# A change to a kernel

A Trainium2 kernel in Tile for eight cores. Each change is traced through the code before it is run; then its result is given, and at the end why.

## The inputs

From the reference program:

~~~python
kernel_name = 'mk_flamingo_gated_d1_seqx_r4_2eb7bf'
~~~

The reference program's inputs, by name, type and shape, before any split over the cores:

~~~text
x: bfloat16 [16, 256, 512]
ctx_2048: bfloat16 [16, 256, 512]
g_xattn: bfloat16 [1]
g_ffn: bfloat16 [1]
L0_xattn_Wq: bfloat16 [512, 2048]
L0_xattn_Wk: bfloat16 [512, 2048]
L0_xattn_Wv: bfloat16 [512, 2048]
L0_xattn_Wo: bfloat16 [2048, 512]
L0_ffn_w_gate: bfloat16 [2048, 512]
L0_ffn_w_up: bfloat16 [2048, 512]
L0_ffn_w_down: bfloat16 [512, 2048]
L0_ffn_ln_weight: bfloat16 [2048]
~~~

## The kernel

This version passes the check below.

~~~python
import numpy as np
import concourse.bass as bass
import concourse.tile as tile
from concourse import mybir
from concourse.replica_groups import get_cc_xor_peer_info
F32 = mybir.dt.float32
BF16 = mybir.dt.bfloat16
ACT = mybir.ActivationFunctionType
ALU = mybir.AluOpType
AX = mybir.AxisListType
CORES = ("core_a", "core_b", "hbm")
GROUPS = [list(range(8))]
MAGIC = 12582912.0
LN_EPS = 1e-5
Q_EPS = 1e-5
RMS_EPS = 1e-6
P = 128
D = 512
COLS = [[(0, 512)], [(0, 512)], [(0, 256), (256, 512)], [(0, 256), (256, 512)]]
KT = 4
H = 16
HG = 4
NG = 4
NT = 4
I = 2048
R_LO = 1e-10
R_HI = 1e10
SCALE = 1.0 / float(np.sqrt(128.0))
LAT = 0.15
PE, DVE, POOL, ACTE = mybir.EngineType.PE, mybir.EngineType.DVE, mybir.EngineType.Pool, mybir.EngineType.Activation
class Op:
    def __init__(self, name, opts, deps, bufs, emit):
        self.name, self.opts, self.deps, self.bufs, self.emit = name, opts, deps, bufs, emit
        self.start = self.end = self.eng = None
        self.lst = 0.0
        self.succ = []
def plan(ops, sequence, caps, held):
    by = {o.name: o for o in ops}
    for o in ops:
        for d in o.deps:
            by[d].succ.append(o)
    t, due = 0.0, {}
    for n in sequence:
        due[n] = t
        t += by[n].opts[0][1]
    order, seen = [], set()
    def visit(o):
        if o.name not in seen:
            seen.add(o.name)
            for n in o.succ:
                visit(n)
            order.append(o)
    for o in ops:
        visit(o)
    users = {}
    for o in order:
        o.lst = min([due.get(o.name, t + 2.0)] + [n.lst - LAT - o.opts[0][1] for n in o.succ])
        for b in o.bufs:
            users.setdefault(b, []).append(o)
    ring, taken, out = {}, set(held), []
    for b in held:
        ring.setdefault(b[0], []).append(b)
    busy = {}
    todo = sorted(ops, key=lambda o: o.lst)
    def ready(o):
        before = [by[d] for d in o.deps]
        for b in o.bufs:
            r = ring.setdefault(b[0], [])
            if b not in taken and len(r) >= caps[b[0]]:
                before += users[r[-caps[b[0]]]]
        if any(p.start is None for p in before):
            return None
        return max([p.end + LAT for p in before], default=0.0)
    while todo:
        cand = {}
        for o in todo:
            at = ready(o)
            if at is not None:
                for e, d in o.opts:
                    begin = max(at, busy.get(e, 0.0))
                    cand.setdefault(e, []).append((begin, o.lst, begin + d, o, e))
        best = []
        for l in cand.values():
            soon = min(c[0] for c in l) + 0.05
            best.append(min((c for c in l if c[0] <= soon), key=lambda c: c[1]))
        o_begin, _, o_end, o, e = min(best, key=lambda c: (round(c[0], 6), c[2]))
        o.start, o.end, o.eng = o_begin, o_end, e
        busy[e] = o_end
        for b in o.bufs:
            if b not in taken:
                taken.add(b)
                ring[b[0]].append(b)
        todo.remove(o)
        out.append(o)
    return out
def input_shard_spec():
    return {
        "x": (CORES, None, None),
        "ctx_2048": (CORES, None, None),
        "L0_ffn_w_gate": (CORES, None),
        "L0_ffn_w_up": (CORES, None),
        "L0_ffn_w_down": (None, CORES),
    }
def kernel(tc, ins, outs):
    nc = tc.nc
    out = outs[0]
    from contextlib import ExitStack
    with ExitStack() as es:
        es.enter_context(nc.allow_low_precision(reason="bf16 matmul operands"))
        es.enter_context(nc.allow_non_contiguous_dma(reason="weight layouts"))
        pool = lambda name, bufs=1, **k: es.enter_context(tc.tile_pool(name=name, bufs=bufs, **k))
        cst = pool("cst")
        act = pool("act")
        wts = pool("wts")
        sml = pool("sml", bufs=4)
        es_a = ExitStack()
        pool_a = lambda name, bufs=1, **k: es_a.enter_context(tc.tile_pool(name=name, bufs=bufs, **k))
        aact = pool_a("aact")
        awts = pool_a("awts", bufs=2)
        qkv = pool_a("qkv", bufs=2)
        wrk = pool_a("wrk", bufs=2)
        ps = pool("ps", bufs=2, space=bass.MemoryType.PSUM)
        ctx_n = aact.tile([P, NT, D], BF16, name="ctx_n")
        ctx_src = ins["ctx_2048"][:, :, :].rearrange("b (s p) d -> p (b s) d", p=P)
        for t in range(NT):
            nc.sync.dma_start(out=ctx_n[:, t, :], in_=ctx_src[:, t, :])
        x_n = act.tile([P, NT, D], BF16, name="x_n")
        ident = cst.tile([P, P], BF16, name="ident")
        nc.gpsimd.memset(ident[:], 1.0)
        nc.gpsimd.affine_select(out=ident[:], in_=ident[:], pattern=[[-1, P]], compare_op=ALU.is_equal, fill=0.0, base=0, channel_multiplier=1)
        wq, wk, wv = [], [], []
        def load_w(lst, key, g, eng):
            t = awts.tile([P, KT, 512], BF16, name=f"{key}_{g}", tag=key)
            eng.dma_start(out=t[:], in_=ins[key][:, g * 512:(g + 1) * 512].rearrange("(k p) n -> p k n", p=P))
            lst.append(t)
        wk.append(awts.tile([P, KT, 512], BF16, name="L0_xattn_Wk_0", tag="L0_xattn_Wk"))
        for j in range(2):
            nc.sync.dma_start(out=wk[0][:, :, j * 256:(j + 1) * 256], in_=ins["L0_xattn_Wk"][:, j * 256:(j + 1) * 256].rearrange("(k p) n -> p k n", p=P))
        x_src = ins["x"][:, :, :].rearrange("b (s p) d -> p (b s) d", p=P)
        for b in range(2):
            nc.sync.dma_start(out=x_n[:, 2 * b:2 * b + 2, :], in_=x_src[:, 2 * b:2 * b + 2, :])
        load_w(wv, "L0_xattn_Wv", 0, nc.sync)
        load_w(wq, "L0_xattn_Wq", 0, nc.sync)
        wg_s = wrk.tile([P, 3, 1024], BF16, name="w_shard", bufs=1)
        nc.sync.dma_start(out=wg_s[:, 0, :].rearrange("p (a h) -> p a h", a=2), in_=ins["L0_ffn_w_gate"][:, :].rearrange("(a p) h -> p a h", p=P))
        nc.sync.dma_start(out=wg_s[:, 1, :].rearrange("p (a h) -> p a h", a=2), in_=ins["L0_ffn_w_up"][:, :].rearrange("(a p) h -> p a h", p=P))
        nc.sync.dma_start(out=wg_s[:, 2, :].rearrange("p (a i) -> p a i", a=4), in_=ins["L0_ffn_w_down"][:, :].rearrange("(a p) i -> p a i", p=P))
        for g in range(1, NG):
            load_w(wk, "L0_xattn_Wk", g, nc.sync)
            load_w(wq, "L0_xattn_Wq", g, nc.sync)
            load_w(wv, "L0_xattn_Wv", g, nc.sync)
        wo = wts.tile([P, H, D], BF16, name="wo")
        nc.sync.dma_start(out=wo[:], in_=ins["L0_xattn_Wo"][:, :].rearrange("(k p) n -> p k n", p=P))
        lnw = cst.tile([P, I], BF16, name="lnw")
        nc.sync.dma_start(out=lnw[:], in_=ins["L0_ffn_ln_weight"][:].partition_broadcast(P))
        gb = cst.tile([P, 2], BF16, name="gb")
        nc.sync.dma_start(out=gb[:, 0:1], in_=ins["g_xattn"][:].partition_broadcast(P))
        nc.sync.dma_start(out=gb[:, 1:2], in_=ins["g_ffn"][:].partition_broadcast(P))
        ones_b = cst.tile([P, 1], BF16, name="ones_b")
        nc.gpsimd.memset(ones_b[:], 1.0)
        ones_f = cst.tile([P, P], F32, name="ones_f")
        nc.gpsimd.memset(ones_f[:], 1.0)
        nhalf = cst.tile([P, 4], F32, name="nhalf")
        nc.gpsimd.memset(nhalf[:], -0.5)
        magic = cst.tile([P, 1], F32, name="magic")
        nc.gpsimd.memset(magic[:], MAGIC)
        tg = cst.tile([P, 2], F32, name="tg")
        nc.scalar.activation(tg[:], gb[:], ACT.Tanh)
        def rsqrt(dst, var, eps, n):
            nc.gpsimd.tensor_scalar(dst, var, eps, None, op0=ALU.add)
            nc.gpsimd.tensor_tensor(out=dst, in0=dst, in1=nhalf[:, :n], op=ALU.pow)
        warm = cst.tile([P, 512], BF16, name="warm")
        nc.vector.memset(warm[:], 0.0)
        def warm_up(n):
            pw = ps.tile([P, 512], F32, name="sc", tag="sc")
            for _ in range(n):
                nc.tensor.matmul(pw[:], warm[:, 0:P], warm[:], start=True, stop=True)
        ctxT = act.tile([P, KT, 512], BF16, name="ctxT")
        xnT = act.tile([P, KT, 512], BF16, name="xnT")
        def transpose_rows(src, dst, t, eng=None):
            pt = ps.tile([P, 1024], BF16, name="tp", tag="tp")
            for k in range(KT):
                nc.tensor.transpose(pt[:, k * P:(k + 1) * P], src[:, k * P:(k + 1) * P], ident[:])
            if eng is nc.scalar:
                nc.scalar.copy(dst[:, :, t * P:(t + 1) * P], pt[:, :512].rearrange("p (k n) -> p k n", k=KT))
            else:
                nc.vector.tensor_copy(dst[:, :, t * P:(t + 1) * P], pt[:, :512].rearrange("p (k n) -> p k n", k=KT))
        def proj_T(w, src, dst, hh, eng, tag="mm"):
            pm = ps.tile([P, 512], F32, name="mm", tag=tag)
            for k in range(KT):
                nc.tensor.matmul(pm[:], w[:, k, hh * P:(hh + 1) * P], src[:, k, :], start=(k == 0), stop=(k == KT - 1))
            if eng is nc.scalar:
                nc.scalar.copy(dst[:, hh, :], pm[:])
            else:
                nc.vector.tensor_copy(dst[:, hh, :], pm[:])
        def proj_V(w, dst, t, eng, tag="mm"):
            pm = ps.tile([P, 512], F32, name="mm", tag=tag)
            for k in range(KT):
                nc.tensor.matmul(pm[:], ctxT[:, k, t * P:(t + 1) * P], w[:, k, :], start=(k == 0), stop=(k == KT - 1))
            if eng is nc.scalar:
                nc.scalar.copy(dst[:, t, :, 0:P], pm[:].rearrange("p (h n) -> p h n", h=HG))
            else:
                nc.vector.tensor_copy(dst[:, t, :, 0:P], pm[:].rearrange("p (h n) -> p h n", h=HG))
        def group_tiles():
            kT = qkv.tile([P, HG, 512], BF16, name="kT")
            qT = qkv.tile([P, HG, 512], BF16, name="qT")
            vN = qkv.tile([P, NT, HG, 130], BF16, name="vN")
            nc.gpsimd.memset(vN[:, :, :, P:P + 2], 1.0)
            return kT, qT, vN
        cur = group_tiles()
        mv = sml.tile([P, NT, 2], F32, name="mv", bufs=1)
        rs1 = sml.tile([P, NT], F32, name="rs1", bufs=1)
        def ln1_stats(t):
            st = sml.tile([P, 6], F32, name="bnst")
            nc.vector.bn_stats(st[:], x_n[:, t, :])
            nc.vector.bn_aggr(mv[:, t, :], st[:])
        xns = []
        def ln1_apply(t):
            xn = wrk.tile([P, D], BF16, name="xn", bufs=NT)
            nc.vector.tensor_scalar(xn[:], x_n[:, t, :], mv[:, t, 0:1], rs1[:, t:t + 1], op0=ALU.subtract, op1=ALU.mult)
            xns.append(xn)
        with tc.manual_schedule(engines={PE, DVE, ACTE}):
            warm_up(4)
            for t in range(NT):
                transpose_rows(ctx_n[:, t, :], ctxT, t, nc.scalar if t % 2 else nc.vector)
            warm_up(2)
            for hh in range(HG):
                proj_T(wk[0], ctxT, cur[0], hh, nc.scalar)
            for b in range(2):
                for t in (2 * b, 2 * b + 1):
                    ln1_stats(t)
                rsqrt(rs1[:, 2 * b:2 * b + 2], mv[:, 2 * b:2 * b + 2, 1], LN_EPS, 2)
                if b:
                    for t in range(2):
                        ln1_apply(t)
            proj_V(wv[0], cur[2], 0, nc.scalar)
            for t in range(2, NT):
                ln1_apply(t)
            for t in range(NT):
                transpose_rows(xns[t][:], xnT, t)
                if t < 3:
                    proj_V(wv[0], cur[2], t + 1, nc.scalar)
            for hh in range(HG):
                proj_T(wq[0], xnT, cur[1], hh, nc.vector if hh % 2 else nc.scalar)
        oT = act.tile([P, H, 512], BF16, name="oT")
        rz = act.tile([P, H, 2, 2], F32, name="rz")
        def scores(tiles, hh):
            kT, qT, vN = tiles
            res = []
            for b in range(2):
                pscore = ps.tile([P, 2, 256], F32, name="sc", tag="sc")
                for kt in range(2):
                    c = b * 256 + kt * P
                    nc.tensor.matmul(pscore[:, kt, :], kT[:, hh, c:c + P], qT[:, hh, b * 256:(b + 1) * 256], start=True, stop=True)
                pr = wrk.tile([P, 2, 256], BF16, name="pr", bufs=4)
                nc.scalar.activation(pr[:], pscore[:], ACT.Exp, scale=SCALE)
                res.append(pr)
            return res
        def attend(tiles, h, hh, prs, pl=None):
            vN = tiles[2]
            on = (pl or wrk).tile([P, 2, 2, P], BF16, name="on", bufs=3)
            for b in range(2):
                pav = ps.tile([P, 2, 256], F32, name="av", tag="av")
                for qt in range(2):
                    for kt in range(2):
                        nc.tensor.matmul(pav[:, qt, 0:P + 1], prs[b][:, kt, qt * P:(qt + 1) * P], vN[:, b * 2 + kt, hh, 0:P + 1], start=(kt == 0), stop=(kt == 1))
                nc.vector.reciprocal(rz[:, h, b, :], pav[:, :, P])
                nc.vector.tensor_tensor(out=on[:, b, :, :], in0=pav[:, :, 0:P], in1=rz[:, h, b, :].unsqueeze(2).to_broadcast([P, 2, P]), op=ALU.mult)
            return on
        def o_transpose(h, on):
            pt = ps.tile([P, 1024], BF16, name="tp", tag="tp")
            for b in range(2):
                for qt in range(2):
                    nc.tensor.transpose(pt[:, (b * 2 + qt) * P:(b * 2 + qt + 1) * P], on[:, b, qt, :], ident[:])
            nc.vector.tensor_copy(oT[:, h, :], pt[:, 0:512])
        wsum = sml.tile([P, 4], F32, name="wsum", bufs=1)
        wsum_all = cst.tile([P, 8, 4], F32, name="wsum_all")
        wffn = wts.tile([P, 8, 3072], BF16, name="wffn")
        wmine = wrk.tile([P, 3072], BF16, name="wmine", bufs=1)
        wm = cst.tile([P, 4], F32, name="wm")
        def ffn_sums():
            nc.gpsimd.memset(wsum[:], 0.0)
            for j in range(3):
                tc.keep_in_program_order(nc.vector.tensor_reduce(wsum[:, j:j + 1], wg_s[:, j, :], axis=AX.X, op=ALU.add, apply_absolute_value=True))
            with tc.collective(replica_groups=GROUPS, shared_outs=[wsum_all[:]], sems=1) as cc:
                (recv,) = cc.sems
                inc = cc.remote_dma_broadcast_einops(wsum_all[:], wsum[:], remote_sem=recv, repeat="R p f -> S p R f")
                cc.wait_inc(recv, inc, acquire=[wsum_all[:]])
        def ffn_quant():
            pm = ps.tile([P, 512], F32, name="mm", tag="mm")
            nc.tensor.matmul(pm[:, 0:32], ones_f[:], wsum_all[:].rearrange("p r f -> p (r f)"), start=True, stop=True)
            nc.vector.tensor_reduce(wm[:], pm[:, 0:32].rearrange("p (r f) -> p f r", f=4), axis=AX.X, op=ALU.add)
            nc.vector.tensor_scalar(wm[:], wm[:], 1.0 / (I * D), Q_EPS, op0=ALU.mult, op1=ALU.max)
            ws = sml.tile([P, 4], F32, name="ws", bufs=1)
            nc.vector.reciprocal(ws[:], wm[:])
            for j in range(3):
                a = wrk.tile([P, 1024], BF16, name="qa", bufs=1)
                b = wrk.tile([P, 1024], BF16, name="qb", bufs=1)
                tq = wrk.tile([P, 1024], BF16, name="tq", bufs=2)
                nc.vector.tensor_scalar(a[:], wg_s[:, j, :], ws[:, j:j + 1], 0.5, op0=ALU.mult, op1=ALU.is_gt)
                nc.vector.tensor_scalar(b[:], wg_s[:, j, :], ws[:, j:j + 1], -0.5, op0=ALU.mult, op1=ALU.is_lt)
                nc.vector.tensor_tensor(out=tq[:], in0=a[:], in1=b[:], op=ALU.subtract)
                pt = ps.tile([P, 1024], BF16, name="tp", tag="tp")
                if j < 2:
                    for r in range(2):
                        for k in range(KT):
                            nc.tensor.transpose(pt[:, k * 256 + r * P:k * 256 + (r + 1) * P], tq[:, r * 512 + k * P:r * 512 + (k + 1) * P], ident[:])
                else:
                    for it in range(2):
                        for k in range(KT):
                            nc.tensor.transpose(pt[:, it * 512 + k * P:it * 512 + (k + 1) * P], tq[:, k * 256 + it * P:k * 256 + (it + 1) * P], ident[:])
                nc.vector.tensor_copy(wmine[:, j * 1024:(j + 1) * 1024], pt[:])
            with tc.collective(replica_groups=GROUPS, shared_outs=[wffn[:]], sems=1) as cc:
                (recv,) = cc.sems
                inc = cc.remote_dma_broadcast_einops(wffn[:], wmine[:], remote_sem=recv, repeat="R p f -> S p R f")
                cc.wait_inc(recv, inc, acquire=[wffn[:]])
        def wo_mm(pm, t, h0=0, h1=H):
            for h in range(h0, h1):
                nc.tensor.matmul(pm[:], oT[:, h, t * P:(t + 1) * P], wo[:, h, :], start=(h == 0), stop=(h == H - 1))
        pwo = []
        pend_av = None
        pend_ot = None
        for g in range(NG):
            nxt = group_tiles() if g + 1 < NG else None
            for hh in range(HG):
                h = g * HG + hh
                prs = scores(cur, hh)
                if nxt is not None:
                    proj_T(wk[g + 1], ctxT, nxt[0], hh, nc.scalar)
                if pend_av is not None:
                    on = attend(*pend_av)
                    if pend_ot is not None:
                        o_transpose(*pend_ot)
                    pend_ot = (pend_av[1], on)
                pend_av = (cur, h, hh, prs)
                if nxt is not None:
                    proj_T(wq[g + 1], xnT, nxt[1], hh, nc.scalar)
                    proj_V(wv[g + 1], nxt[2], hh, nc.vector)
                else:
                    if hh == 2:
                        pwo += [ps.tile([P, 512], F32, name="mm", tag="mm") for _ in range(2)]
                        wo_mm(pwo[0], 0, 0, 4)
            if g == 0:
                ffn_sums()
            if g == 1:
                ffn_quant()
            cur = nxt
        on = attend(*pend_av)
        chk = sml.tile([P, 64], F32, name="chk", bufs=1)
        cnt = sml.tile([P, 1], F32, name="cnt", bufs=1)
        rzf = rz[:].rearrange("p h b q -> p (h b q)")
        nc.vector.tensor_scalar(chk[:], rzf, R_LO, None, op0=ALU.is_gt)
        nc.vector.scalar_tensor_tensor(chk[:], rzf, R_HI, chk[:], op0=ALU.is_lt, op1=ALU.mult, accum_out=cnt[:])
        o_transpose(*pend_ot)
        wo_mm(pwo[1], 1, 0, 8)
        o_transpose(pend_av[1], on)
        pc = ps.tile([P, 512], F32, name="sc", tag="sc")
        nc.tensor.matmul(pc[:, 0:1], ones_f[:], cnt[:], start=True, stop=True)
        unsafe = sml.tile([P, 1], mybir.dt.int32, name="unsafe", bufs=1)
        nc.vector.tensor_scalar(unsafe[:], pc[:, 0:1], P * 64 - 0.5, None, op0=ALU.is_lt)
        wo_mm(pwo[1], 1, 8, H)
        wo_mm(pwo[0], 0, 4, H)
        es_a.close()
        wrk = pool("wrk2", bufs=2, reuse_waits="tile")
        x1 = act.tile([P, NT, D], F32, name="x1")
        sg = cst.tile([P, NT], F32, name="sg")
        cu = cst.tile([P, NT], F32, name="cu")
        cu2 = cst.tile([P, NT], F32, name="cu2")
        dsc = cst.tile([P, 1], F32, name="dsc")
        nc.vector.tensor_scalar(dsc[:], wm[:, 2:3], tg[:, 1:2], 1.0 / 127.0, op0=ALU.mult, op1=ALU.mult)
        xqT = act.tile([P, KT, 512], BF16, name="xqT")
        def exact_attention():
            with tc.tile_pool(name="slow", bufs=1) as sp:
                for g in range(NG):
                    kT = sp.tile([P, HG, 512], BF16, name="s_kT")
                    qT = sp.tile([P, HG, 512], BF16, name="s_qT")
                    vN = sp.tile([P, NT, HG, 130], BF16, name="s_vN")
                    nc.vector.memset(vN[:, :, :, P:P + 2], 1.0)
                    for key in ("L0_xattn_Wk", "L0_xattn_Wq", "L0_xattn_Wv"):
                        w = sp.tile([P, KT, 512], BF16, name="s_w")
                        nc.sync.dma_start(out=w[:], in_=ins[key][:, g * 512:(g + 1) * 512].rearrange("(k p) n -> p k n", p=P))
                        for hh in range(HG):
                            if key == "L0_xattn_Wk":
                                proj_T(w, ctxT, kT, hh, nc.scalar, "av")
                            elif key == "L0_xattn_Wq":
                                proj_T(w, xnT, qT, hh, nc.vector, "av")
                            else:
                                proj_V(w, vN, hh, nc.vector, "av")
                    for hh in range(HG):
                        prs = []
                        for b in range(2):
                            pscore = ps.tile([P, 2, 256], F32, name="sc", tag="sc")
                            for qt in range(2):
                                c = b * 256 + qt * P
                                nc.tensor.matmul(pscore[:, qt, :], qT[:, hh, c:c + P], kT[:, hh, b * 256:(b + 1) * 256], start=True, stop=True)
                            nb = sml.tile([P, 2], F32, name="nb")
                            nc.vector.tensor_reduce(nb[:], pscore[:], axis=AX.X, op=ALU.max)
                            nc.vector.tensor_scalar(nb[:], nb[:], -SCALE, None, op0=ALU.mult)
                            pq = sp.tile([P, 2, 256], BF16, name="s_pq")
                            for qt in range(2):
                                nc.scalar.activation(pq[:, qt, :], pscore[:, qt, :], ACT.Exp, bias=nb[:, qt:qt + 1], scale=SCALE)
                            pt = ps.tile([P, 1024], BF16, name="tp", tag="tp")
                            for kt in range(2):
                                for qt in range(2):
                                    j = kt * 2 + qt
                                    nc.tensor.transpose(pt[:, j * P:(j + 1) * P], pq[:, qt, kt * P:(kt + 1) * P], ident[:])
                            pr = sp.tile([P, 2, 256], BF16, name=f"s_pr{b}")
                            nc.vector.tensor_copy(pr[:].rearrange("p k q -> p (k q)"), pt[:, 0:512])
                            prs.append(pr)
                        on = attend((kT, qT, vN), g * HG + hh, hh, prs, sp)
                        o_transpose(g * HG + hh, on)
        def x1_evac(pm, t):
            nc.vector.scalar_tensor_tensor(x1[:, t, :], pm[:], tg[:, 0:1], x_n[:, t, :], op0=ALU.mult, op1=ALU.add)
        flag = nc.values_load(unsafe[0:1, 0:1], min_val=0, max_val=1)
        with tc.If(flag != 0):
            exact_attention()
            for t in range(2):
                wo_mm(pwo[t], t)
        out_r = out[:, :, :].rearrange("b s d -> (b s) d").rearrange("(r t p) d -> p r t d", r=8, t=NT)
        yall = act.tile([P, NT, D], BF16, name="yall")
        eng = {DVE: nc.vector, POOL: nc.gpsimd, ACTE: nc.scalar}
        RING = dict(mm=2, sc=2, av=2, tp=2, d=2, qf=4, xq=2, sgb=3, hb=3, zb=2, qb=3, hq=2)
        FORM = dict(
            mm=([P, 512], F32), sc=([P, 512], F32), av=([P, 512], F32), tp=([P, 1024], BF16),
            d=([P, D], F32), qf=([P, 512], F32), xq=([P, D], BF16), sgb=([P, 512], F32), hb=([P, 512], BF16),
            zb=([P, I], BF16), qb=([P, I], BF16), hq=([P, 16, P], BF16),
        )
        tiles = {("mm", ("w", t)): pwo[t] for t in range(2)}
        held = list(tiles)
        small = sml.tile([P, 16, NT], F32, name="small", bufs=1)
        ssq = sml.tile([P, NT, 4], F32, name="ssq", bufs=1)
        zm = sml.tile([P, NT, 4], F32, name="zm", bufs=1)
        bn = sml.tile([P, NT, 6], F32, name="bn2", bufs=1)
        mv2 = sml.tile([P, NT, 2], F32, name="mv2", bufs=1)
        NM, RS, DM, AX_, RA, QS, S1, Z1, R1, CR, YM, RY, Q2, OS = range(14)
        def sv(k, t):
            return small[:, k, t:t + 1]
        def tl(tag, key):
            if (tag, key) not in tiles:
                shape, dt = FORM[tag]
                tiles[tag, key] = (ps if tag in ("mm", "sc", "av", "tp") else wrk).tile(shape, dt, name=tag, tag=tag, bufs=RING[tag])
            return tiles[tag, key]
        ops = []
        def add(name, opts, deps, bufs, emit):
            ops.append(Op(name, opts, list(deps), list(bufs), emit))
        MM, TR = 0.263, 0.066
        def add_wo(t):
            for i in range(4):
                add(f"W{t}{i}", [(PE, 4 * MM)], [f"W{t}{i - 1}"] if i else [], [("av", ("w", t))],
                    lambda e, i=i: wo_mm(tl("av", ("w", t)), t, 4 * i, 4 * i + 4))
        def add_ln2(t):
            w = ("av" if t > 1 else "mm", ("w", t))
            b_d, b_q, b_x, b_t = ("d", t), ("qf", ("l", t)), ("xq", t), ("tp", ("x", t))
            add(f"ev{t}", [(DVE, .663)], [f"W{t}3"] if t > 1 else [], [w], lambda e: x1_evac(tl(*w), t))
            def stats(e):
                nc.vector.bn_stats(bn[:, t, :], x1[:, t, :])
                nc.vector.bn_aggr(mv2[:, t, :], bn[:, t, :])
            add(f"bn{t}", [(DVE, .8)], [f"ev{t}"], [], stats)
            add(f"rs{t}", [(POOL, .85)], [f"bn{t}"], [], lambda e: rsqrt(sv(RS, t), mv2[:, t, 1:2], LN_EPS, 1))
            if t:
                add(f"nm{t}", [(POOL, .175)], [f"bn{t}"], [], lambda e: nc.gpsimd.tensor_scalar(sv(NM, t), mv2[:, t, 0:1], -1.0, None, op0=ALU.mult))
                add(f"d{t}", [(ACTE, .613)], [f"nm{t}"], [b_d], lambda e: nc.scalar.activation(tl(*b_d)[:], x1[:, t, :], ACT.Identity, bias=sv(NM, t), scale=1.0))
            else:
                add(f"d{t}", [(DVE, .396)], [f"bn{t}"], [b_d], lambda e: nc.vector.tensor_scalar(tl(*b_d)[:], x1[:, t, :], mv2[:, t, 0:1], None, op0=ALU.subtract))
            add(f"dm{t}", [(DVE, .602)], [f"d{t}"], [b_d], lambda e: nc.vector.tensor_reduce(sv(DM, t), tl(*b_d)[:], axis=AX.X, op=ALU.max, apply_absolute_value=True))
            def scale(e):
                nc.vector.tensor_scalar(sv(AX_, t), sv(DM, t), sv(RS, t), Q_EPS, op0=ALU.mult, op1=ALU.max)
                nc.vector.reciprocal(sv(RA, t), sv(AX_, t))
                nc.vector.tensor_scalar(sv(QS, t), sv(RA, t), sv(RS, t), 127.0, op0=ALU.mult, op1=ALU.mult)
            add(f"ax{t}", [(DVE, .6)], [f"dm{t}", f"rs{t}"], [], scale)
            add(f"sg{t}", [(POOL, .233)], [f"ax{t}"], [], lambda e: nc.gpsimd.tensor_scalar(sg[:, t:t + 1], sv(AX_, t), wm[:, 0:1], 1.0 / 127.0, op0=ALU.mult, op1=ALU.mult))
            def up_scale(e):
                nc.gpsimd.tensor_scalar(cu[:, t:t + 1], sv(AX_, t), wm[:, 1:2], 1.0 / 127.0, op0=ALU.mult, op1=ALU.mult)
                nc.gpsimd.tensor_scalar(cu2[:, t:t + 1], cu[:, t:t + 1], cu[:, t:t + 1], 1.0 / I, op0=ALU.mult, op1=ALU.mult)
            add(f"cu{t}", [(POOL, .56)], [f"ax{t}"], [], up_scale)
            def scaled(e):
                if e is ACTE:
                    nc.scalar.activation(tl(*b_q)[:], tl(*b_d)[:], ACT.Identity, bias=magic[:], scale=sv(QS, t))
                else:
                    nc.vector.tensor_scalar(tl(*b_q)[:], tl(*b_d)[:], sv(QS, t), MAGIC, op0=ALU.mult, op1=ALU.add)
            add(f"lq{t}", [(DVE, .396)] if t == 0 else [(ACTE, .707), (DVE, .396)], [f"ax{t}"], [b_d, b_q], scaled)
            add(f"xq{t}", [(DVE, .335)], [f"lq{t}"], [b_q, b_x], lambda e: nc.vector.tensor_scalar(tl(*b_x)[:], tl(*b_q)[:], MAGIC, 127.0, op0=ALU.subtract, op1=ALU.min))
            def transposes(e):
                for k in range(KT):
                    nc.tensor.transpose(tl(*b_t)[:, k * P:(k + 1) * P], tl(*b_x)[:, k * P:(k + 1) * P], ident[:])
            add(f"X{t}", [(PE, 4 * TR)], [f"xq{t}"], [b_x, b_t], transposes)
            add(f"Xc{t}", [(DVE, .331)], [f"X{t}"], [b_t], lambda e: nc.vector.tensor_copy(xqT[:, :, t * P:(t + 1) * P], tl(*b_t)[:, :512].rearrange("p (k n) -> p k n", k=KT)))
        def wgu(j, k, c):
            return wffn[:, 2 * c:2 * c + 2, j * 1024 + k * 256:j * 1024 + (k + 1) * 256]
        def add_chunk(t, c):
            b_g, b_u, b_s, b_h, b_z = ("mm", ("g", t, c)), ("sc", ("u", t, c)), ("sgb", (t, c)), ("hb", (t, c)), ("zb", t)
            sl = slice(c * 512, (c + 1) * 512)
            def mms(b, j):
                for k in range(KT):
                    nc.tensor.matmul(tl(*b)[:].rearrange("p (r i) -> p r i", r=2), xqT[:, k, t * P:(t + 1) * P], wgu(j, k, c), start=(k == 0), stop=(k == KT - 1))
            add(f"G{t}{c}", [(PE, 4 * MM)], [f"Xc{t}"], [b_g], lambda e: mms(b_g, 0))
            add(f"U{t}{c}", [(PE, 4 * MM)], [f"Xc{t}"], [b_u], lambda e: mms(b_u, 1))
            add(f"si{t}{c}", [(ACTE, .571)], [f"G{t}{c}", f"sg{t}"], [b_g, b_s], lambda e: nc.scalar.activation(tl(*b_s)[:], tl(*b_g)[:], ACT.Silu, scale=sg[:, t:t + 1]))
            add(f"hb{t}{c}", [(DVE, .602)], [f"si{t}{c}", f"U{t}{c}"], [b_u, b_s, b_h], lambda e: nc.vector.tensor_tensor(out=tl(*b_h)[:], in0=tl(*b_s)[:], in1=tl(*b_u)[:], op=ALU.mult))
            def square(e):
                sq = wrk.tile([P, 512], BF16, name="sq")
                nc.scalar.activation(sq[:], tl(*b_h)[:], ACT.Square, accum_out=ssq[:, t, c:c + 1])
            add(f"sq{t}{c}", [(ACTE, .613)], [f"hb{t}{c}"], [b_h], square)
            add(f"zb{t}{c}", [(DVE, .335)], [f"hb{t}{c}"], [b_h, b_z], lambda e: nc.vector.tensor_tensor(out=tl(*b_z)[:, sl], in0=tl(*b_h)[:], in1=lnw[:, sl], op=ALU.mult))
            add(f"zm{t}{c}", [(DVE, .602)], [f"zb{t}{c}"], [b_z], lambda e: nc.vector.tensor_reduce(zm[:, t, c:c + 1], tl(*b_z)[:, sl], axis=AX.X, op=ALU.max, apply_absolute_value=True))
        def add_row(t):
            b_z, b_b, b_h = ("zb", t), ("qb", t), ("hq", t)
            add(f"s1{t}", [(DVE, .073)], [f"sq{t}{c}" for c in range(4)], [], lambda e: nc.vector.tensor_reduce(sv(S1, t), ssq[:, t, :], axis=AX.X, op=ALU.add))
            add(f"z1{t}", [(DVE, .073)], [f"zm{t}{c}" for c in range(4)], [], lambda e: nc.vector.tensor_reduce(sv(Z1, t), zm[:, t, :], axis=AX.X, op=ALU.max))
            def rms(e):
                nc.gpsimd.tensor_scalar(sv(R1, t), sv(S1, t), cu2[:, t:t + 1], RMS_EPS, op0=ALU.mult, op1=ALU.add)
                nc.gpsimd.tensor_tensor(out=sv(R1, t), in0=sv(R1, t), in1=nhalf[:, 0:1], op=ALU.pow)
                nc.gpsimd.tensor_scalar(sv(CR, t), sv(R1, t), cu[:, t:t + 1], None, op0=ALU.mult)
            add(f"cr{t}", [(POOL, 1.2)], [f"s1{t}", f"cu{t}"], [], rms)
            def scale(e):
                nc.vector.tensor_scalar(sv(YM, t), sv(Z1, t), sv(CR, t), Q_EPS, op0=ALU.mult, op1=ALU.max)
                nc.vector.reciprocal(sv(RY, t), sv(YM, t))
                nc.vector.tensor_scalar(sv(Q2, t), sv(CR, t), sv(RY, t), 127.0, op0=ALU.mult, op1=ALU.mult)
            add(f"q2{t}", [(DVE, .6)], [f"z1{t}", f"cr{t}"], [], scale)
            add(f"os{t}", [(POOL, .257)], [f"q2{t}"], [], lambda e: nc.gpsimd.tensor_scalar(sv(OS, t), sv(YM, t), dsc[:], None, op0=ALU.mult))
            def quant(e, c):
                q = tl("qf", (t, c))
                if e is ACTE:
                    nc.scalar.activation(q[:], tl(*b_z)[:, c * 512:(c + 1) * 512], ACT.Identity, bias=magic[:], scale=sv(Q2, t))
                else:
                    nc.vector.tensor_scalar(q[:], tl(*b_z)[:, c * 512:(c + 1) * 512], sv(Q2, t), MAGIC, op0=ALU.mult, op1=ALU.add)
            def half(e, h):
                for j in range(8):
                    it = h * 8 + j
                    nc.tensor.transpose(tl("tp", (t, h))[:, j * P:(j + 1) * P], tl(*b_b)[:, it * P:(it + 1) * P], ident[:])
            for c in range(4):
                b_q = ("qf", (t, c))
                add(f"qf{t}{c}", [(ACTE, .707), (DVE, .396)], [f"q2{t}"], [b_z, b_q], lambda e, c=c: quant(e, c))
                add(f"qr{t}{c}", [(DVE, .335)], [f"qf{t}{c}"], [b_q, b_b], lambda e, c=c: nc.vector.tensor_scalar(tl(*b_b)[:, c * 512:(c + 1) * 512], tl("qf", (t, c))[:], MAGIC, 127.0, op0=ALU.subtract, op1=ALU.min))
            for h in range(2):
                add(f"T{t}{h}", [(PE, 8 * TR)], [f"qr{t}{2 * h}", f"qr{t}{2 * h + 1}"], [b_b, ("tp", (t, h))], lambda e, h=h: half(e, h))
                add(f"Tc{t}{h}", [(DVE, .598)], [f"T{t}{h}"], [("tp", (t, h)), b_h], lambda e, h=h: nc.vector.tensor_copy(tl(*b_h)[:, h * 8:(h + 1) * 8, :], tl("tp", (t, h))[:].rearrange("p (j n) -> p j n", j=8)))
            def down(e, p, i):
                lo, hi = COLS[t][p]
                for it in range(4 * i, 4 * i + 4):
                    r, a = it // 2, it % 2
                    nc.tensor.matmul(tl("av", (t, p))[:, lo:hi], tl(*b_h)[:, it, :], wffn[:, r, 2048 + a * 512 + lo:2048 + a * 512 + hi], start=(it == 0), stop=(it == 15))
            def store(e, p):
                lo, hi = COLS[t][p]
                nc.vector.scalar_tensor_tensor(yall[:, t, lo:hi], tl("av", (t, p))[:, lo:hi], sv(OS, t), x1[:, t, lo:hi], op0=ALU.mult, op1=ALU.add)
            for p, (lo, hi) in enumerate(COLS[t]):
                for i in range(4):
                    add(f"D{t}{p}{i}", [(PE, 4 * MM * (hi - lo) / 512)], ([f"D{t}{p}{i - 1}"] if i else [f"D{t}{p - 1}3"] if p else []) + [f"Tc{t}{i // 2}"], [b_h, ("av", (t, p))], lambda e, p=p, i=i: down(e, p, i))
                add(f"st{t}{p}", [(DVE, .663 * (hi - lo) / 512)], [f"D{t}{p}3", f"os{t}"], [("av", (t, p))], lambda e, p=p: store(e, p))
        def landing(t):
            return (oT if t < 2 else wo)[:, (t % 2) * 8:(t % 2 + 1) * 8, :]
        def gather(t):
            with tc.collective(replica_groups=GROUPS, shared_outs=[landing(t)], sems=1) as cc:
                (recv,) = cc.sems
                inc = cc.remote_dma_broadcast_einops(landing(t), yall[:, t, :], remote_sem=recv, repeat="R p f -> S p R f")
                cc.wait_inc(recv, inc, acquire=[landing(t)])
            nc.sync.dma_start(out=out_r[:, :, t, :], in_=landing(t))
        add("B0", [(POOL, 1.2)], ["st00"], [], lambda e: gather(0))
        for t in range(2, NT):
            add_wo(t)
        for t in range(NT):
            add_ln2(t)
            for c in range(4):
                add_chunk(t, c)
            add_row(t)
        sequence = []
        for w in "W2 W30 W31 X0 W32 W33 X1 C00123 X2 C10123 X3 C20 T0 C21 D0 C223 C301 T1 C323 D1 T2 D2 T3 D3".split():
            t = w[1]
            if w[0] == "W":
                sequence += [w] if w[2:] else [w + str(i) for i in range(4)]
            elif w[0] == "C":
                sequence += [g + t + c for c in w[2:] for g in "GU"]
            elif w[0] == "T":
                sequence += [w + "0", w + "1"]
            elif w[0] == "D":
                sequence += [f"{w}{p}{i}" for p in range(len(COLS[int(t)])) for i in range(4)]
            else:
                sequence.append(w)
        with tc.manual_schedule(engines={PE, DVE, ACTE, POOL}):
            silu_table = sml.tile([P, 1], F32, name="silu_table", bufs=1)
            nc.scalar.activation(silu_table[:], magic[:], ACT.Silu)
            for o in plan(ops, sequence, RING, held):
                o.emit(o.eng)
        pieces = [(t, lo, hi) for t in range(1, NT) for lo, hi in COLS[t]]
        with tc.collective(replica_groups=GROUPS, shared_outs=[landing(t) for t in range(1, NT)], sems=len(pieces)) as cc:
            cc.wait_entry_barrier(synchronizes=[])
            for arm in tc.SwitchCoreId([mybir.EngineType.Pool, mybir.EngineType.SP], n=128):
                rank = arm.logical % 8
                if rank:
                    to = get_cc_xor_peer_info(arm.logical, rank, node_id_4=arm.node_id_4)
                    for (t, lo, hi), sem in zip(pieces, cc.sems):
                        cc.remote_dma(landing(t)[:, rank, lo:hi], yall[:, t, lo:hi], remote_sem=sem, pid=to.peer_pid, routing_id=to.peer_routing_id, dma_engine_mask=to.peer_dma_mask)
                else:
                    for (t, lo, hi), sem in zip(pieces, cc.sems):
                        n = 0
                        for k in range(1, 8):
                            fr = get_cc_xor_peer_info(arm.logical + k, k, node_id_4=arm.node_id_4)
                            n += bin(fr.peer_dma_mask).count("1")
                        cc.wait_inc(sem, n, acquire=[landing(t)[:, 1:8, lo:hi]])
                        nc.sync.dma_start(out=out_r[:, 0, t, lo:hi], in_=yall[:, t, lo:hi])
                        nc.sync.dma_start(out=out_r[:, 1:8, t, lo:hi], in_=landing(t)[:, 1:8, lo:hi])
~~~

## The check

Each version is built for the chip and then run in the instruction-level simulator with its race detector on. The run must end, and the outputs must be finite and agree with the reference within bounds. A version can fail by a data race, a semaphore race, a deadlock, NaN or inf, wrong values, a read of memory that it has not written, or a refusal by the build. The simulator fills memory that was never written with NaN and refuses most reads of bytes that still belong to an earlier tile. Tile gives a tile its slot at its first write; tiles of one tag take their slots in the order in which the code first writes them, while other ready work may be reordered; a deadlock over slots is found when the kernel is built.

## Change 1, to the kernel above

~~~diff
--- before.py
+++ after.py
@@ -43,6 +43,8 @@
     for n in sequence:
         due[n] = t
         t += by[n].opts[0][1]
+        if n[0] == "D" and n[-1] == "3":
+            due["st" + n[1:3]] = t + 0.5
     order, seen = [], set()
     def visit(o):
         if o.name not in seen:
@@ -549,13 +551,17 @@
                 add(f"st{t}{p}", [(DVE, .663 * (hi - lo) / 512)], [f"D{t}{p}3", f"os{t}"], [("av", (t, p))], lambda e, p=p: store(e, p))
         def landing(t):
             return (oT if t < 2 else wo)[:, (t % 2) * 8:(t % 2 + 1) * 8, :]
+        pieces = [(t, lo, hi) for t in range(1, NT) for lo, hi in COLS[t]]
+        ccs = []
+        def open_exchange():
+            ccs.append(es.enter_context(tc.collective(replica_groups=GROUPS, shared_outs=[oT[:], wo[:]], sems=1 + len(pieces))))
         def gather(t):
-            with tc.collective(replica_groups=GROUPS, shared_outs=[landing(t)], sems=1) as cc:
-                (recv,) = cc.sems
-                inc = cc.remote_dma_broadcast_einops(landing(t), yall[:, t, :], remote_sem=recv, repeat="R p f -> S p R f")
-                cc.wait_inc(recv, inc, acquire=[landing(t)])
+            cc = ccs[0]
+            inc = cc.remote_dma_broadcast_einops(landing(t), yall[:, t, :], remote_sem=cc.sems[0], repeat="R p f -> S p R f")
+            cc.wait_inc(cc.sems[0], inc, acquire=[landing(t)])
             nc.sync.dma_start(out=out_r[:, :, t, :], in_=landing(t))
-        add("B0", [(POOL, 1.2)], ["st00"], [], lambda e: gather(0))
+        add("CC", [(POOL, .2)], ["W23", "W33"], [], lambda e: open_exchange())
+        add("B0", [(POOL, .2)], ["st00", "CC"], [], lambda e: gather(0))
         for t in range(2, NT):
             add_wo(t)
         for t in range(NT):
@@ -581,21 +587,19 @@
             nc.scalar.activation(silu_table[:], magic[:], ACT.Silu)
             for o in plan(ops, sequence, RING, held):
                 o.emit(o.eng)
-        pieces = [(t, lo, hi) for t in range(1, NT) for lo, hi in COLS[t]]
-        with tc.collective(replica_groups=GROUPS, shared_outs=[landing(t) for t in range(1, NT)], sems=len(pieces)) as cc:
-            cc.wait_entry_barrier(synchronizes=[])
-            for arm in tc.SwitchCoreId([mybir.EngineType.Pool, mybir.EngineType.SP], n=128):
-                rank = arm.logical % 8
+        cc = ccs[0]
+        cc.wait_entry_barrier(synchronizes=[])
+        for arm in tc.SwitchCoreId([POOL, mybir.EngineType.SP], n=128):
+            rank = arm.logical % 8
+            for (t, lo, hi), sem in zip(pieces, cc.sems[1:]):
                 if rank:
                     to = get_cc_xor_peer_info(arm.logical, rank, node_id_4=arm.node_id_4)
-                    for (t, lo, hi), sem in zip(pieces, cc.sems):
-                        cc.remote_dma(landing(t)[:, rank, lo:hi], yall[:, t, lo:hi], remote_sem=sem, pid=to.peer_pid, routing_id=to.peer_routing_id, dma_engine_mask=to.peer_dma_mask)
+                    cc.remote_dma(landing(t)[:, rank, lo:hi], yall[:, t, lo:hi], remote_sem=sem, pid=to.peer_pid, routing_id=to.peer_routing_id, dma_engine_mask=to.peer_dma_mask)
                 else:
-                    for (t, lo, hi), sem in zip(pieces, cc.sems):
-                        n = 0
-                        for k in range(1, 8):
-                            fr = get_cc_xor_peer_info(arm.logical + k, k, node_id_4=arm.node_id_4)
-                            n += bin(fr.peer_dma_mask).count("1")
-                        cc.wait_inc(sem, n, acquire=[landing(t)[:, 1:8, lo:hi]])
-                        nc.sync.dma_start(out=out_r[:, 0, t, lo:hi], in_=yall[:, t, lo:hi])
-                        nc.sync.dma_start(out=out_r[:, 1:8, t, lo:hi], in_=landing(t)[:, 1:8, lo:hi])
+                    n = 0
+                    for k in range(1, 8):
+                        fr = get_cc_xor_peer_info(arm.logical + k, k, node_id_4=arm.node_id_4)
+                        n += bin(fr.peer_dma_mask).count("1")
+                    cc.wait_inc(sem, n, acquire=[landing(t)[:, 1:8, lo:hi]])
+                    nc.sync.dma_start(out=out_r[:, 0, t, lo:hi], in_=yall[:, t, lo:hi])
+                    nc.sync.dma_start(out=out_r[:, 1:8, t, lo:hi], in_=landing(t)[:, 1:8, lo:hi])
~~~

### Trace

1. The hunks in order.
 - `plan`: a sequence entry that starts with `D` and ends in `3` also sets `due["st" + n[1:3]]`. This touches only the order and the engines that `plan` picks.
 - `pieces` moves up. `open_exchange` enters one `tc.collective` on `es` with `shared_outs=[oT[:], wo[:]]` and `sems=1 + len(pieces)`.
 - `gather` uses `ccs[0]` and `cc.sems[0]` in place of its own collective.
 - New op `CC` on POOL after `W23` and `W33`. `B0` gains `CC` as a dependency, and its cost is .2.
 - The tail uses the same object, `cc.sems[1:]`, and the piece loop moves outside the `if rank`.

2. `due` keys. `COLS` has 1, 1, 2, 2 entries, so the D names are D000..D003, D100..D103, D200..D213 and D300..D313, each four characters.
 - First: D003 gives `n[1:3]` = "00", so "st00". Middle: D203 gives "st20". Last: D313 gives "st31".
 - Each of these is an op added by `add_row`. Keys are read only through `due.get(o.name, ...)`, so even a stray key would do no harm.
 - No `st` name occurs in `sequence`, so no later assignment replaces these values.

3. Can the new priorities break the plan? An earlier `st` lowers `lst` for `os` through `n.lst - LAT - o.opts[0][1]`.
 - `ready` still demands that every dependency has started and, for a new slot, that all of `users[r[-caps[b[0]]]]` have started.
 - The jam to look for is `hb` (3 slots) filled by chunks of row 2 while `zb` (2 slots) waits for row 0. Row 2's `zb` needs the `qf` ops of row 0, which need row 0's `hb`.
 - `sequence` places `C00123` first and `C20` after `C10123` and X3. Row 0's G and U ops are therefore due well ahead, and the change pulls row ends earlier rather than later.
 - First writers stay the ops that take the tiles: `lq` or `qf` for `qf`, `si` for `sgb`, `Tc` for `hq`. `st` takes only `("av", (t, p))`, already taken by `D{t}{p}0`. Tag order therefore still equals emission order.

4. `av` by hand. Two slots go to `("w",2)` and `("w",3)`. `(0,0)` then needs W20..W23 and `ev2` started, and `(1,0)` needs `W3x` and `ev3`. Then `(2,0)` follows `st00`, `(2,1)` follows `st10`, `(3,0)` follows `st20` and `(3,1)` follows `st21`. Pulling `st` forward frees these slots sooner, so no cycle arises from it.

5. Is any byte of `oT` or `wo` still needed when `CC` opens? Readers of `oT` and `wo` are the `wo_mm` calls: the early `pwo` ones, those inside `tc.If(flag != 0)`, and W20..W33.
 - The `W` chain gives `[f"W{t}{i - 1}"]`, so `W23` and `W33` are the last of each row. Everything else was emitted before the plan.
 - Writers of `oT` are the `o_transpose` copies, all earlier in the trace.
 - `CC` lists both last ops, so it is emitted after them, and the declared outs cover both tiles for dependency tracking. Emission is not completion on PE, but the tracked accesses of those tiles precede the entry. How the ready signal is attached to them is inside the builder; the Trainium skill does not say.

6. Does the wider region clash with something between `CC` and the tail? `xqT`, `yall`, `wffn` and `x1` are separate tiles. `landing(0)` is `oT[:, 0:8, :]`, `landing(1)` is `oT[:, 8:16, :]`, and 2 and 3 are the halves of `wo`. The only touches are the broadcast, the output DMA of `landing(0)`, and the piece transfers. No local compute writes `oT` or `wo` again.

7. Semaphore counts. `pieces` is (1,0,512), (2,0,256), (2,256,512), (3,0,256), (3,256,512), so five; `sems` is six.
 - `cc.sems[0]` receives only the broadcast, and its wait uses the returned `inc`.
 - `zip(pieces, cc.sems[1:])` pairs five with five. Piece 0 uses sem 1 on sender and receiver alike, and the last uses sem 5.
 - Each receiver gets one transfer from each of seven peers per sem. `n` adds `peer_dma_mask` bits for k = 1..7, the same arithmetic as before. No sem serves two streams, which answers the DMA page's warning in the Trainium skill that two in-flight DMAs sharing a semaphore can fill one another's count.

8. Loop inversion. In an arm with rank 3, the old code issued five `remote_dma` calls, and the new loop issues the same five with `to` recomputed from unchanged arguments. For rank 0, each piece waits and then issues two output DMAs, as before. `POOL` is `mybir.EngineType.Pool`, so the arms run on the same engines.

9. Could a remote write reach a peer before that peer is ready? `B0` depends on `CC`, so the collective exists when `ccs[0]` is read, and `B0` is emitted long before the tail.
 - The broadcast in `gather` has no explicit entry wait. `ffn_sums` likewise calls the broadcast with none and passes, so the printed text is consistent with an entry wait inside the broadcast.
 - The tail then calls `cc.wait_entry_barrier(synchronizes=[])` on the same object. Is a second wait harmful? If the barrier wait is a plain threshold, it returns at once; if it consumes or asserts single use, it hangs or is refused. The deciding lines are not printed.
 - For the pieces, the barrier covers all of `oT` and `wo`, so writes into `landing(1)`..`landing(3)` fall under the same entry.

10. Nesting of contexts. The collective is entered inside `tc.manual_schedule` and closed when `es` unwinds, after that block and after the arms. `es` is last-in first-out, and `wrk2`, `sml`, `ps`, `act` and `wts` were entered earlier. The collective thus closes before the pools holding its tiles. Whether the builder objects to entering inside a manual schedule and leaving outside it is not shown.

11. Deadlock across cores. On Pool the order is `CC`, then at some point `B0`, with `rs`, `cr` and `os` ops around them.
 - `B0` comes after `st00`. `st00` needs `os0`, already started in the plan, so no Pool op that `st00` needs sits behind `B0`.
 - A peer's broadcast needs only its own `st00` and the entry signals. Entry signals come from `CC`, which in the plan depends only on W ops. Every core runs the same list, so no circular wait appears.

12. Data in and out. The broadcast reads `yall[:, 0, :]`, written whole by `st00` since `COLS[0]` is one piece. The output DMA of `landing(0)` follows `cc.wait_inc(..., acquire=[landing(0)])`. In the tail, slot 0 of the other landings is never written, and it is never read: row 0 is stored from `yall` and rows 1:8 from `landing(t)[:, 1:8, lo:hi]`.

13. Weighing. No certain fault was found. The riskiest new access is the pieces' remote write into `oT`/`wo` under an entry opened before the D phase; `["W23", "W33"]` closes it, as the last readers of both tiles. The residue is the repeated entry wait and the non-nested lifetime, where a refusal by the build ranks first and a hang second. The forecast is a pass.

Verdict before the run: it passes the check (chance of passing: 66 in 100).

### Result

The version passed the check.

## Why change 1 passed

A near version failed with a data race:

~~~text
concourse.bass_interp.WorkerRaceCondition: Worker process crashed during simulation: 1 (exit code 1), 3 (exit code 1), 4 (exit code 1), 5 (exit code 1), 6 (exit code 1), 7 (exit code 1), 8 (exit code 1)
Worker 1 raised bass_rust.RaceCondition: Multi-core race on oT_343: prior op issued by core 0, current op issued by core 1 (detected on core 0)
WRITE(oT_343) without proper synchronization with prior op READ(oT_343) which is core 0 PE instruction #1089, but this WRITE is only synchronized with core 0 PE instructions through #1086.
Prior Instruction I-5206 :  PE Ldweights in=[dt.bfloat16@oT_343_set+768:[[8192, 128], [1, 128]]] tile_size=(128, 128) tile_position=(0, 0)  layer=timed_kernel
[cut]
~~~

From that version to this one:

~~~diff
--- before.py
+++ after.py
@@ -553,10 +553,14 @@
             return (oT if t < 2 else wo)[:, (t % 2) * 8:(t % 2 + 1) * 8, :]
         pieces = [(t, lo, hi) for t in range(1, NT) for lo, hi in COLS[t]]
-        cc = es.enter_context(tc.collective(replica_groups=GROUPS, shared_outs=[oT[:], wo[:]], sems=1 + len(pieces)))
+        ccs = []
+        def open_exchange():
+            ccs.append(es.enter_context(tc.collective(replica_groups=GROUPS, shared_outs=[oT[:], wo[:]], sems=1 + len(pieces))))
         def gather(t):
+            cc = ccs[0]
             inc = cc.remote_dma_broadcast_einops(landing(t), yall[:, t, :], remote_sem=cc.sems[0], repeat="R p f -> S p R f")
             cc.wait_inc(cc.sems[0], inc, acquire=[landing(t)])
             nc.sync.dma_start(out=out_r[:, :, t, :], in_=landing(t))
-        add("B0", [(POOL, .2)], ["st00"], [], lambda e: gather(0))
+        add("CC", [(POOL, .2)], ["W23", "W33"], [], lambda e: open_exchange())
+        add("B0", [(POOL, .2)], ["st00", "CC"], [], lambda e: gather(0))
         for t in range(2, NT):
             add_wo(t)
@@ -584,4 +588,5 @@
             for o in plan(ops, sequence, RING, held):
                 o.emit(o.eng)
+        cc = ccs[0]
         cc.wait_entry_barrier(synchronizes=[])
         for arm in tc.SwitchCoreId([POOL, mybir.EngineType.SP], n=128):
~~~

The version passed. The easiest break was the moment the exchange over `oT` and `wo` opens: `shared_outs=[oT[:], wo[:]]` offers both tiles to the peers, while `add_wo(t)` for t = 2, 3 still reads them inside the plan. The line that keeps it right is `add("CC", [(POOL, .2)], ["W23", "W33"], [], lambda e: open_exchange())`, with `"CC"` among the dependencies of `B0`: the collective is created after the last `wo_mm` calls are emitted.

The near version created it before the plan. Its message reports a WRITE(oT_343) issued by core 1 against core 0's PE read #1089, synchronized only through #1086. The prior instruction is an Ldweights at `oT_343_set+768` with row step 8192. Counted in elements, that is h = 1, t = 2; in bytes, h = 0, t = 3. Either way it is a `wo_mm` of row 2 or 3 with h below 8, inside `landing(0)`. The write is therefore likely the peer's broadcast in `gather(0)`; the message does not name that instruction.

The rule, from the message and these lines: entry permission covers only local accesses traced before the collective is opened. How the builder attaches the signal is not printed. The original kernel opened a collective inside `gather`; its protection of `wo_mm` is likely the same tracking.

On a chip. No chip run of this version is shown, and a pass in the simulator leaves that open.

The trace in hindsight. The forecast was right. Step 5 decided it: "`CC` lists both last ops, so it is emitted after them"; step 13 names the same line.

Step 6 is false: "The only touches are the broadcast, the output DMA of `landing(0)`, and the piece transfers". The rank-0 stores also read `landing(t)[:, 1:8, lo:hi]`, as step 12 says.

Step 8 is false: "each piece waits and then issues two output DMAs". `wait_inc` executes nothing by default; of a piece's two stores, only the one that reads the acquired landing waits for that piece's count, and the `yall` store does not depend on it.

Step 7 is false where it says "No sem serves two streams". Each piece semaphore counts the transfers of seven peers, and `cc.sems[0]` counts the pushes of every sender of the broadcast. That is harmless because each wait asks for the whole total, `n` or `inc`, so no partial count lets a reader through.

Steps 5, 9 and 10 rested on unprinted builder lines. The pass settles, for the simulator, that the explicit entry wait after the broadcast and the lifetime across `manual_schedule` are accepted. Step 13 singled out the pieces; the near message instead falls in `landing(0)`, the broadcast's target.

To carry over. When a change opens one collective earlier or widens its `shared_outs`, list every local reader and writer of those tiles' old contents still to be emitted, and check that the opening comes after the last of them.
